# A change to a kernel

A Trainium2 kernel in raw Bass. Each change is traced through the code before it is run; then its result is given, and at the end why.

## The inputs

From the reference program:

~~~python
kernel_name = 'mk_conv_attn_hybrid_d4_conv_nchw256_r2_ca5b5f'
~~~

The reference program's inputs, by name, type and shape:

~~~text
x: float32 [8, 128, 32, 32]
L0_conv_Wq: float32 [64, 128]
L0_conv_bq: float32 [64]
L0_conv_Wk: float32 [64, 128]
L0_conv_bk: float32 [64]
L0_conv_Wv: float32 [128, 128]
L0_conv_bv: float32 [128]
L0_conv_gamma: float32 [1]
L1_conv_weight: float32 [1, 128, 1, 1]
L1_conv_bias: float32 [1, 128, 1, 1]
L2_attn_kln_weight: float32 [8, 1, 16]
L2_attn_kln_bias: float32 [8, 1, 16]
L2_attn_vln_weight: float32 [8, 1, 16]
L2_attn_vln_bias: float32 [8, 1, 16]
L2_ffn_Wr: float32 [128, 8]
L2_ffn_br: float32 [8]
L2_ffn_ln_g: float32 [8, 128]
L2_ffn_ln_b: float32 [8, 128]
L2_ffn_W1: float32 [8, 128, 512]
L2_ffn_b1: float32 [8, 512]
L2_ffn_W2: float32 [8, 512, 128]
L2_ffn_b2: float32 [8, 128]
L3_attn_w_qkv: float32 [384, 128]
L3_attn_b_qkv: float32 [384]
L3_attn_rel_pos: float32 [4, 63]
L3_attn_w_out: float32 [128, 128]
L3_attn_b_out: float32 [128]
L3_ffn_router_w: float32 [8, 128]
L3_ffn_w1: float32 [8, 341, 128]
L3_ffn_w2: float32 [8, 128, 341]
L3_ffn_w3: float32 [8, 341, 128]
~~~

## The kernel

This version passes the check below. Parts that the changes do not touch are left out, as marked.

~~~python
from contextlib import ExitStack
import concourse.bass as bass
from concourse import mybir
ALU = mybir.AluOpType
ACT = mybir.ActivationFunctionType
AX = mybir.AxisListType
F32 = mybir.dt.float32
F32R = mybir.dt.float32r
BF16 = mybir.dt.bfloat16
I32 = mybir.dt.int32
P = 128
B, C, N = 8, 128, 1024
NT = N // P
TT = B * NT
LAG = 4
CQ = C // 2
HALF = 512
class Tools:
    def __init__(self, nc, ctx):
        self.nc, self.ctx = nc, ctx
    def sbuf(self, name, shape, dtype=F32):
        return self.ctx.enter_context(self.nc.sbuf_tensor(name, shape, dtype))
    def psum(self, name, shape, dtype=F32):
        return self.ctx.enter_context(self.nc.psum_tensor(name, shape, dtype))
    def sem(self, name):
        return self.ctx.enter_context(self.nc.semaphore(name))
class RoomTools(Tools):
    def __init__(self, nc, ctx, room):
        super().__init__(nc, ctx)
        self.room, self.used = room, 0
# ... lines 31 to 41 left out
class ClearedTools(Tools):
    def __init__(self, nc, ctx):
        super().__init__(nc, ctx)
        self.sems = []
        ctx.callback(self.clear)
    def clear(self):
        self.nc.clear_and_free_semaphores(self.sems)
        self.nc.all_engine_barrier()
    def sem(self, name):
        self.sems.append(self.nc.alloc_semaphore(name))
        return self.sems[-1]
class Steps:
    def __init__(self, engine, sem):
        self.engine, self.sem, self.n, self.base, self.per = engine, sem, 0, 0, None
# ... lines 56 to 62 left out
    def did(self, instruction):
        instruction.then_inc(self.sem, 1)
        self.n += 1
    def settle(self):
        self.engine.wait_ge(self.sem, self.base + self.n)
    def then(self, instruction):
        self.did(instruction)
        self.settle()
def row_to_all(ap, parts=P):
    return ap.partition_broadcast(parts)
# ... lines 73 to 292 left out
GROUP = 32
WHITEN_STEPS = 5
WHITEN_EPS = 1e-05
# ... lines 296 to 489 left out
HC = C // HEADS2
TOKEN_EPS = 1e-05
HEAD_EPS = 1e-05
class TokenNorm:
    def __init__(self, t, tag, twice=False):
        self.bn = t.sbuf(f"{tag}norm_bn", [P, TT, 6])
        self.mean = t.sbuf(f"{tag}norm_mean", [P, TT])
        self.half = t.sbuf(f"{tag}norm_half", [P, TT])
        self.var = t.sbuf(f"{tag}norm_var", [P, TT])
        self.eps_var = t.sbuf(f"{tag}norm_eps_var", [P, TT])
        self.root = [t.sbuf(f"{tag}norm_root{i}", [P, TT]) for i in range(1 + twice)]
        self.rstd = t.sbuf(f"{tag}norm_rstd", [P, TT])
        self.stats_sem = t.sem(f"{tag}norm_stats")
        self.steps_sem = t.sem(f"{tag}norm_steps")
        self.asked = t.sem(f"{tag}norm_asked")
        self.rooted = t.sem(f"{tag}norm_rooted")
        self.asked_n = self.rooted_n = self.stats_n = 0
        self.steps = None
# ... lines 508 to 513 left out
    def run(self, dve, tokens, start=0, end=B):
# ... lines 515 to 559 left out
def linear_attention(nc, ins, ident, tokens):
    with ExitStack() as ctx:
# ... lines 562 to 585 left out
        GS = slice(256, 256 + C)
# ... lines 587 to 783 left out
E = 8
UNIT = 256
KT = UNIT // P
SEND = 4
BIG = 3.0e38
ROUND = 1.5 * 2.0 ** 23
PB = B // 2
PT = TT // 2
class Plan:
    def __init__(self, tiles, parts):
        self.tiles, self.parts, self.groups = tiles, parts, len(tiles)
        self.units = [(2 * n * P + E * (UNIT - 1)) // UNIT for n in tiles]
        self.first_tile, self.first_unit = ([sum(n[:g]) for g in range(self.groups + 1)] for n in (tiles, self.units))
        self.all_units = self.first_unit[-1]
        self.group_of = [g for g, n in enumerate(self.units) for _ in range(n)]
        assert all(n % SEND == 0 for n in tiles)
        assert [(self.first_tile[a], self.first_tile[b]) for a, b in parts] == [(0, PT), (PT, TT)]
    def of_groups(self, scratch):
        return [scratch[n][self.units[:g].count(n)] for g, n in enumerate(self.units)]
GELU_PLAN = Plan([16, 16, 32], [(0, 2), (2, 3)])
SILU_PLAN = Plan([32, 20, 12], [(0, 1), (1, 3)])
class Expert:
    def __init__(self, kind, width):
        self.gelu = kind == "gelu"
        self.width = width
        self.even = width + width % 2
        self.chunks = [(k, min(P, width - k)) for k in range(0, width, P)]
        self.products = 1 if self.gelu else 2
class PartNorm:
    def __init__(self, t, tag, twice, pieces):
        self.pieces = pieces
        self.bn = t.sbuf(f"{tag}norm_bn", [P, PT, 6])
        self.half = t.sbuf(f"{tag}norm_half", [P, PT])
        self.var = t.sbuf(f"{tag}norm_var", [P, PT])
        self.eps_var = t.sbuf(f"{tag}norm_eps_var", [P, PT])
        self.mean = t.sbuf(f"{tag}norm_mean", [P, TT])
        self.root = [t.sbuf(f"{tag}norm_root{i}", [P, TT]) for i in range(1 + twice)]
        self.rstd = t.sbuf(f"{tag}norm_rstd", [P, TT])
        self.shift = t.sbuf(f"{tag}norm_shift", [P, TT])
        self.stats_sem = t.sem(f"{tag}norm_stats")
        self.asked = t.sem(f"{tag}norm_asked")
        self.rooted = t.sem(f"{tag}norm_rooted")
        self.ready = t.sem(f"{tag}norm_ready")
    def tiles_of(self, piece):
        first, end = self.pieces[piece]
        return slice(first * NT, end * NT)
    def wait_ready(self, engine, b):
        engine.wait_ge(self.ready, 1 + [first <= b < end for first, end in self.pieces].index(True))
# ... lines 832 to 871 left out
class Route:
    def __init__(self, t, kind, plan, by_vector, router, rbias, ident, tokens, normed, gates, places, owners, tag, pieces, brief, held=()):
        self.kind, self.plan, self.router, self.rbias, self.ident = kind, plan, router, rbias, ident
        self.tokens, self.normed, self.gates, self.places, self.owners = tokens, normed, gates, places, owners
        self.share = by_vector
        self.logits = t.sbuf(f"{tag}logits", [P, PT, E])
        self.work = t.sbuf(f"{tag}work", [P, PT, E])
        self.masks = [t.sbuf(f"{tag}mask{i}", [P, PT, E]) for i in range(2)]
        self.best = [t.sbuf(f"{tag}best{i}", [P, PT]) for i in range(2)]
        self.first = t.sbuf(f"{tag}first", [P, PT])
        self.rank = t.sbuf(f"{tag}rank", [P, E])
        self.rank_i = t.sbuf(f"{tag}rank_i", [P, E], I32)
        self.chosen = t.sbuf(f"{tag}chosen", [P, E * PT], BF16)
        self.upper = t.sbuf(f"{tag}upper", [P, P], BF16)
        self.ones = t.sbuf(f"{tag}ones", [P, P], BF16)
        self.ones_row = t.sbuf(f"{tag}ones_row", [P, E * PT])
        self.count = t.sbuf(f"{tag}count", [P, E * PT])
        self.before = t.sbuf(f"{tag}before", [P, E * PT])
        most = max(b - a for a, b in plan.parts)
        self.total, self.running, self.padded, self.ends, self.shift = (
            t.sbuf(f"{tag}{name}", [P, most, E]) for name in ("total", "running", "padded", "ends", "shift"))
        self.slot_i = t.sbuf(f"{tag}slot_i", [1, max(plan.units)], I32)
        self.slot_f = t.sbuf(f"{tag}slot_f", [1, max(plan.units)])
        self.passed = t.sbuf(f"{tag}passed", [1, max(plan.units), E])
        self.owner_f = t.sbuf(f"{tag}owner_f", [1, plan.all_units])
        self.slot_no = t.sbuf(f"{tag}slot_no", [P, PT, 2])
        self.part_i = [t.sbuf(f"{tag}part{i}", [P, PT, 2], I32) for i in range(2)]
        self.held = {part: t.sbuf(f"{tag}ahead{part}", [P, E * PT]) for part in held}
        self.norm = PartNorm(brief, tag, kind.gelu, pieces)
        self.uT = [brief.sbuf(f"{tag}uT{i}", [P, N]) for i in range(2)]
        self.constants = t.sem(f"{tag}constants")
        self.pool_steps = t.sem(f"{tag}pool_steps")
        self.steps_sem = t.sem(f"{tag}steps")
        self.by_vector = t.sem(f"{tag}by_vector")
        self.by_scalar = t.sem(f"{tag}by_scalar")
        self.turn_ready = t.sem(f"{tag}turn_ready")
        self.uT_ready = t.sem(f"{tag}uT_ready")
        self.score_ready = t.sem(f"{tag}score_ready")
        self.score_taken = t.sem(f"{tag}score_taken")
        self.exp_asked = t.sem(f"{tag}exp_asked")
        self.exp_done = t.sem(f"{tag}exp_done")
        self.chosen_ready = t.sem(f"{tag}chosen_ready")
        self.counted = t.sem(f"{tag}counted")
        self.placed = t.sem(f"{tag}placed")
        self.owned = t.sem(f"{tag}owned")
        self.steps = None
        self.turn, self.score, self.ahead, self.totals = ([None, None] for _ in range(4))
    def use(self, part, turn, score, ahead, totals):
        self.turn[part], self.score[part], self.ahead[part], self.totals[part] = turn, score, ahead, totals
# ... lines 921 to 945 left out
    def score_batch(self, pe, b):
# ... lines 947 to 953 left out
        done.then_inc(self.score_ready, 1)
    def count_part(self, pe, part):
        pe.wait_ge(self.constants, 1)
        pe.wait_ge(self.chosen_ready, part + 1)
        pe.matmul(self.ahead[part][:, 0:E * PT], self.upper[:, :], self.chosen[:, :], start=True, stop=True
                  ).then_inc(self.counted, 1)
        pe.matmul(self.totals[part][:, 0:E * PT], self.ones[:, :], self.chosen[:, :], start=True, stop=True
                  ).then_inc(self.counted, 1)
    def normalise_by_scalar(self, act, b):
        norm = self.norm
        norm.wait_ready(act, b)
        for j in range(self.share[b // PB], NT):
            at = b * NT + j
            done = act.activation(self.normed[:, at, :], self.tokens[:, at, :], ACT.Identity,
                                  bias=norm.shift[:, at:at + 1], scale=norm.rstd[:, at:at + 1])
        done.then_inc(self.by_scalar, 1)
    def take_turned(self, act, b):
        act.wait_ge(self.turn_ready, b + 1)
        if b >= 2:
            act.wait_ge(self.score_ready, b - 1)
        for h in range(2):
            done = act.activation(self.uT[b % 2][:, HALF * h:HALF * h + HALF],
                                  self.turn[b // PB][b % len(self.turn[b // PB])][h][:, :], ACT.Copy)
        done.then_inc(self.uT_ready, 1)
    def exponents(self, act, part):
        act.wait_ge(self.exp_asked, part + 1)
        act.activation(self.work[:, :, :], self.work[:, :, :], ACT.Exp).then_inc(self.exp_done, 1)
        act.activation(self.best[1][:, :], self.best[1][:, :], ACT.Exp).then_inc(self.exp_done, 1)
    def normalise_by_vector(self, dve, b):
        norm = self.norm
        for j in range(self.share[b // PB]):
            at = b * NT + j
            done = dve.tensor_scalar(self.normed[:, at, :], self.tokens[:, at, :], norm.mean[:, at:at + 1],
                                     norm.rstd[:, at:at + 1], ALU.subtract, ALU.mult)
        done.then_inc(self.by_vector, 1)
    def take_scores(self, dve, b):
        dve.wait_ge(self.score_ready, b + 1)
        banks = self.score[b // PB]
        j = b % PB * NT
        dve.tensor_copy(self.logits[:, j:j + NT, :],
                        banks[b % len(banks)][:, 0:NT * E].rearrange("p (j e) -> p j e", e=E)
                        ).then_inc(self.score_taken, 1)
    def take_totals(self, dve, part):
        dve.wait_ge(self.counted, 2 * part + 2)
        self.steps.then(dve.tensor_copy(self.count[:, :], self.totals[part][:, 0:E * PT]))
    def take_ahead(self, dve, part):
        self.steps.then(dve.tensor_copy(self.held[part][:, :], self.ahead[part][:, 0:E * PT]))
    def adjust(self, dve, steps, part):
        logits, over_e = self.logits, [P, PT, E]
        dve.wait_ge(self.score_taken, (part + 1) * PB)
        steps.then(dve.tensor_tensor(logits[:, :, :], logits[:, :, :],
                                     self.norm.root[1][:, PT * part:PT * part + PT].unsqueeze(2).to_broadcast(over_e),
                                     ALU.mult))
        steps.then(dve.tensor_tensor(logits[:, :, :], logits[:, :, :],
                                     self.rbias[:, :].unsqueeze(1).to_broadcast(over_e), ALU.add))
    def place(self, dve, steps, part):
        for _ in self.place_in_pieces(dve, steps, part):
            pass
    def place_in_pieces(self, dve, steps, part):
        kind, norm, masks, best, plan = self.kind, self.norm, self.masks, self.best, self.plan
        logits, work, first, before, count = self.logits, self.work, self.first, self.before, self.count
        over_e = [P, PT, E]
        ranks = self.rank[:, :].unsqueeze(1).to_broadcast(over_e)
        flat = lambda x: x.rearrange("p a b -> p (a b)")
        groups = range(*plan.parts[part])
        tile0, tile1 = PT * part, PT * part + PT
        all_tiles = slice(tile0, tile1)
        tiles_of = [slice(plan.first_tile[g] - tile0, plan.first_tile[g + 1] - tile0) for g in groups]
        of_group = lambda x, i: x[:, E * tiles_of[i].start:E * tiles_of[i].stop].rearrange("p (e t) -> p t e", e=E)
        G = len(groups)
        total, running, padded, ends, shift = (
            x[:, 0:G, :] for x in (self.total, self.running, self.padded, self.ends, self.shift))
        dve.wait_ge(self.constants, 1)
        dve.wait_ge(self.score_taken, (part + 1) * PB)
        if kind.gelu and part not in self.held:
            self.adjust(dve, steps, part)
            yield
        for r in range(2):
            steps.then(dve.tensor_reduce(best[r][:, :], logits[:, :, :] if r == 0 else work[:, :, :],
                                         AX.X, ALU.max))
            steps.then(dve.tensor_tensor(masks[r][:, :, :], logits[:, :, :] if r == 0 else work[:, :, :],
                                         best[r][:, :].unsqueeze(2).to_broadcast(over_e), ALU.is_ge))
            yield
            steps.then(dve.tensor_tensor(masks[r][:, :, :], masks[r][:, :, :], ranks, ALU.mult))
            steps.then(dve.tensor_reduce(first[:, :], masks[r][:, :, :], AX.X, ALU.max))
            yield
            steps.then(dve.tensor_tensor(masks[r][:, :, :], masks[r][:, :, :],
                                         first[:, :].unsqueeze(2).to_broadcast(over_e), ALU.is_equal))
            if r == 0:
                steps.then(dve.scalar_tensor_tensor(out=work[:, :, :], in0=masks[0][:, :, :], scalar=-BIG,
                                                    in1=logits[:, :, :], op0=ALU.mult, op1=ALU.add))
                yield
        for i, tiles in enumerate(tiles_of):
            done = dve.tensor_tensor(of_group(self.chosen, i), masks[0][:, tiles, :], masks[1][:, tiles, :],
                                     ALU.add)
        done.then_inc(self.chosen_ready, 1)
        steps.did(dve.tensor_tensor(work[:, :, :], logits[:, :, :],
                                    best[0][:, :].unsqueeze(2).to_broadcast(over_e), ALU.subtract))
        dve.tensor_tensor(best[1][:, :], best[1][:, :], best[0][:, :], ALU.subtract).then_inc(self.exp_asked, 1)
        yield
        if part in self.held:
            yield
        else:
            self.take_totals(dve, part)
        steps.did(dve.tensor_tensor_scan(before[:, :], self.ones_row[:, :], count[:, :], 0.0, ALU.mult, ALU.add))
        for i in range(G):
            steps.did(dve.tensor_reduce(total[:, i, :], of_group(count, i).rearrange("p t e -> p e t"), AX.X,
                                        ALU.add))
        steps.settle()
        yield
        steps.did(dve.tensor_tensor_scan(flat(running), self.ones_row[:, 0:G * E], flat(total), 0.0,
                                         ALU.mult, ALU.add))
        steps.then(dve.tensor_scalar(flat(padded), flat(total), (UNIT - 1) / 2.0, 1.0 / UNIT, ALU.add, ALU.mult))
        steps.then(dve.tensor_scalar(flat(padded), flat(padded), ROUND, None, ALU.add))
        steps.then(dve.tensor_scalar(flat(padded), flat(padded), -ROUND, float(UNIT), ALU.add, ALU.mult))
        for i in range(G):
            steps.did(dve.tensor_tensor_scan(ends[:, i, :], self.ones_row[:, 0:E], padded[:, i, :], 0.0,
                                             ALU.mult, ALU.add))
        steps.settle()
        yield
        steps.did(dve.tensor_tensor(flat(shift), flat(ends), flat(padded), ALU.subtract))
        steps.did(dve.tensor_tensor(flat(total), flat(running), flat(total), ALU.subtract))
        steps.then(dve.tensor_tensor(before[:, :], before[:, :], count[:, :], ALU.subtract))
        steps.did(dve.tensor_tensor(flat(shift), flat(shift), flat(total), ALU.subtract))
        steps.then(dve.tensor_tensor(before[:, :], before[:, :], self.held.get(part, self.ahead[part])[:, 0:E * PT], ALU.add))
        yield
        for i, g in enumerate(groups):
            steps.did(dve.tensor_tensor(of_group(before, i), of_group(before, i),
                                        shift[:, i, :].unsqueeze(1).to_broadcast([P, plan.tiles[g], E]), ALU.add))
        steps.settle()
        dve.wait_ge(self.exp_done, 2 * part + 2)
        if not kind.gelu:
            steps.then(dve.tensor_reduce(first[:, :], work[:, :, :], AX.X, ALU.add))
        for r in range(2):
            for i, tiles in enumerate(tiles_of):
                steps.did(dve.tensor_tensor(work[:, tiles, :], masks[r][:, tiles, :], of_group(before, i),
                                            ALU.mult))
            steps.settle()
            steps.then(dve.tensor_reduce(self.slot_no[:, :, r], work[:, :, :], AX.X, ALU.add))
            yield
        places = self.places[:, all_tiles, :].rearrange("p a b -> p (a b)")
        part_i = [flat(x[:, :, :]) for x in self.part_i]
        steps.then(dve.tensor_copy(part_i[0], flat(self.slot_no[:, :, :])))
        steps.did(dve.tensor_scalar(places, part_i[0], -UNIT, None, ALU.bitwise_and))
        steps.did(dve.tensor_scalar(part_i[1], part_i[0], P - 1, 1, ALU.bitwise_and, ALU.logical_shift_left))
        steps.settle()
        steps.then(dve.tensor_scalar(part_i[0], part_i[0], 7, UNIT // P - 1, ALU.logical_shift_right,
                                     ALU.bitwise_and))
        steps.then(dve.tensor_tensor(places, places, part_i[1], ALU.bitwise_or))
        dve.tensor_tensor(places, places, part_i[0], ALU.bitwise_or).then_inc(self.placed, 1)
        yield
        for i, g in enumerate(groups):
            n = plan.units[g]
            at = slice(plan.first_unit[g], plan.first_unit[g + 1])
            steps.then(dve.tensor_tensor(self.passed[:, 0:n, :],
                                         ends[0:1, i, :].unsqueeze(1).to_broadcast([1, n, E]),
                                         self.slot_f[:, 0:n].unsqueeze(2).to_broadcast([1, n, E]), ALU.is_le))
            steps.then(dve.tensor_reduce(self.owner_f[:, at], self.passed[:, 0:n, :], AX.X, ALU.add))
            steps.then(dve.tensor_scalar(self.owner_f[:, at], self.owner_f[:, at], float(E - 1), None, ALU.min))
            dve.tensor_copy(self.owners[:, at], self.owner_f[:, at]).then_inc(self.owned, 1)
            dve.wait_ge(self.owned, g + 1)
            yield
        gates = self.gates[:, all_tiles, :]
        if kind.gelu:
            steps.then(dve.tensor_scalar(best[0][:, :], best[1][:, :], 1.0, None, ALU.add))
        else:
            steps.then(dve.scalar_tensor_tensor(out=best[0][:, :], in0=first[:, :], scalar=1e-09,
                                                in1=best[1][:, :], op0=ALU.mult, op1=ALU.add))
            steps.then(dve.tensor_scalar(best[0][:, :], best[0][:, :], 1.0, None, ALU.add))
        steps.then(dve.reciprocal(best[0][:, :], best[0][:, :]))
        steps.did(dve.tensor_copy(gates[:, :, 0], best[0][:, :]))
        steps.did(dve.tensor_tensor(gates[:, :, 1], best[1][:, :], best[0][:, :], ALU.mult))
        steps.settle()
def send_group(pool, plan, g, normed, places, sorted_rows, sent, pauses=True):
    for at in range(plan.first_tile[g], plan.first_tile[g + 1]):
        for r in range(2):
            pool.indirect_dma_start(
                out=sorted_rows[g], out_offset=bass.IndirectOffsetOnAxis(ap=places[:, at, r:r + 1], axis=0),
                in_=normed[:, at, :], in_offset=None).then_inc(sent[g], 16)
        if at % 2 == 1 and pauses:
            pool.wait_ge(sent[g], (at + 1 - plan.first_tile[g]) * 2 * 16)
class Units:
    TO_UP, TO_DOWN, COUNT = 2, 4, 7
    def __init__(self, t, kind, plan, sent, w_up, w_down, up_bias, down_bias, ident, tokens, normed, gates, places, owners,
                 sorted_rows, sorted_results, tag, banks, adds, brief=None):
        brief = brief or t
        self.plan, self.sent, self.adds = plan, sent, adds
        self.NU = plan.all_units
        self.STEPS = self.NU + self.TO_DOWN
        self.kind, self.w_up, self.w_down, self.up_bias, self.down_bias = kind, w_up, w_down, up_bias, down_bias
        self.ident, self.tokens, self.normed, self.gates, self.places = ident, tokens, normed, gates, places
        self.owners, self.sorted_rows, self.sorted_results = owners, sorted_rows, sorted_results
        self.row_units = [x.rearrange("(u p k) c -> u p (k c)", p=P, k=KT) for x in sorted_rows]
        self.result_units = [x.rearrange("(u p k) c -> u p (k c)", p=P, k=KT) for x in sorted_results]
        chunks = len(kind.chunks)
        self.fetch = [t.sbuf(f"{tag}fetch{i}", [P, SEND, 2, C]) for i in range(2)]
        self.xq = [brief.sbuf(f"{tag}xq{i}", [P, KT, C]) for i in range(4)]
        self.yq = [brief.sbuf(f"{tag}yq{i}", [P, KT, C]) for i in range(4)]
        self.xT = [[brief.sbuf(f"{tag}xT_{part}{i}", [P, UNIT], F32R) for part in ("high", "low")] for i in range(2)]
        self.w_now = [brief.sbuf(f"{tag}w_now{i}", [P, 2 * kind.products, kind.even], F32R) for i in range(2)]
        self.b_now = [brief.sbuf(f"{tag}b_now{i}", [P, chunks]) for i in range(4)] if kind.gelu else None
        self.silu = None if kind.gelu else brief.sbuf(f"{tag}silu", [P, chunks, UNIT])
        self.hT = [brief.sbuf(f"{tag}hT{i}", [P, chunks, UNIT]) for i in range(2)]
        pair = [x[:, :].rearrange("p (m c) -> p m c", m=2) for x in banks]
        if kind.gelu:
            self.up = [[pair[2 * i + k] for k in range(2)] for i in range(2)]
            self.turned, self.down = [banks[4], banks[5]], [banks[6], banks[7]]
        else:
            self.up = [[pair[3 * i + k] for k in range(3)] for i in range(2)]
            self.turned, self.down = [banks[6]] * 2, [banks[7]] * 2
        self.alone = 0 if kind.gelu else 1
        self.fetched = [t.sem(f"{tag}fetched{i}") for i in range(2)]
        self.x_loaded = [t.sem(f"{tag}x_loaded{i}") for i in range(4)]
        self.y_stored = [t.sem(f"{tag}y_stored{i}") for i in range(4)]
        self.stepped = t.sem(f"{tag}stepped")
        self.x_high = t.sem(f"{tag}x_high")
        self.xT_ready = t.sem(f"{tag}xT_ready")
        self.w_ready = t.sem(f"{tag}w_ready")
        self.silu_ready = None if kind.gelu else t.sem(f"{tag}silu_ready")
        self.hT_ready = t.sem(f"{tag}hT_ready")
        self.y_ready = t.sem(f"{tag}y_ready")
        self.added = t.sem(f"{tag}added")
        self.added_both = t.sem(f"{tag}added_both")
        self.tiles_added = 0
    def bring(self, pool, groups):
        places, fetch, fetched = self.places, self.fetch, self.fetched
        plan = self.plan
        def fetch_group(g):
            for i in range(4):
                pool.wait_ge(self.y_stored[i], 16 * len(range(i, plan.first_unit[g + 1], 4)))
            for n in range(plan.first_tile[g] // SEND, plan.first_tile[g + 1] // SEND):
                if n >= 2:
                    pool.wait_ge(self.added_both, (n - 1) * SEND)
                for i in range(SEND):
                    for r in range(2):
                        pool.indirect_dma_start(
                            out=fetch[n % 2][:, i, r, :], out_offset=None, in_=self.sorted_results[g],
                            in_offset=bass.IndirectOffsetOnAxis(ap=places[:, n * SEND + i, r:r + 1], axis=0)
                            ).then_inc(fetched[n % 2], 16)
                    if i % 2 == 1:
                        pool.wait_ge(fetched[n % 2], (n // 2 * SEND + i + 1) * 2 * 16)
        for g in groups:
            fetch_group(g)
    def wait_for_stores(self, engine):
        for i in range(4):
            engine.wait_ge(self.y_stored[i], 16 * len(range(i, self.NU, 4)))
    def sync(self, sp):
        plan, NU = self.plan, self.NU
        def load(u):
            g = plan.group_of[u]
            if u == plan.first_unit[g]:
                sp.wait_ge(self.sent[g], 2 * plan.tiles[g] * 16)
            if u >= 4:
                sp.wait_ge(self.stepped, u - 3)
            sp.dma_start(self.xq[u % 4][:, :, :].rearrange("p k c -> p (k c)"), self.row_units[g][u - plan.first_unit[g]]
                         ).then_inc(self.x_loaded[u % 4], 16)
        def store(u):
            g = plan.group_of[u]
            sp.wait_ge(self.y_ready, u + 1)
            sp.dma_start(self.result_units[g][u - plan.first_unit[g]], self.yq[u % 4][:, :, :].rearrange("p k c -> p (k c)")
                         ).then_inc(self.y_stored[u % 4], 16)
        for u in range(NU):
            load(u)
            if u >= self.TO_DOWN + 4:
                store(u - self.TO_DOWN - 4)
        for u in range(NU - self.TO_DOWN - 4, NU):
            store(u)
        for i in range(4):
            sp.wait_ge(self.y_stored[i], 16 * len(range(i, NU, 4)))
    def tensor(self, pe, route=None):
        kind, chunks, up, w_now, xT, hT = self.kind, self.kind.chunks, self.up, self.w_now, self.xT, self.hT
        turned, down, alone = self.turned, self.down, self.alone
        xT_ready, hT_ready, y_ready = self.xT_ready, self.hT_ready, self.y_ready
        def product(out, left, right, part, columns):
            pe.matmul(out, left[:, part, columns], right[0][:, :], start=True, stop=False)
            pe.matmul(out, left[:, part, columns], right[1][:, :], start=False, stop=False)
            pe.matmul(out, left[:, part + 1, columns], right[0][:, :], start=False, stop=True)
        def go_up(u):
            i = u % 2
            pe.wait_ge(xT_ready, u + 1)
            pe.wait_ge(self.w_ready, u + 1)
            if u >= 2:
                pe.wait_ge(hT_ready, u - 1)
            for k, (at, width) in enumerate(chunks):
                for m in range(kind.products):
                    if kind.gelu:
                        out = up[i][k // 2][:, k % 2, :]
                    elif k < 2:
                        out = up[i][m][:, k, :]
                    else:
                        out = up[i][2][0:width, m, :]
                    product(out, w_now[i], xT[i], 2 * m, slice(at, at + width))
        def turn(u):
            pe.wait_ge(self.x_loaded[u % 4], (u // 4 + 1) * 16)
            if u >= 2 - alone:
                pe.wait_ge(xT_ready, u - 1 + alone)
            for k in range(KT):
                done = pe.transpose(turned[u % 2][:, P * k:P * k + P], self.xq[u % 4][:, k, :], self.ident[:, :])
            return done
        def go_down(u):
            if route and u == self.plan.first_unit[self.plan.parts[1][0]]:
                pe.wait_ge(route.owned, self.plan.groups)
            e = pe.value_load(self.owners[0:1, u:u + 1], min_val=0, max_val=E - 1)
            pe.wait_ge(hT_ready, u + 1)
            if u >= 2 - alone:
                pe.wait_ge(y_ready, u - 1 + alone)
            for k in range(KT):
                for i, (_, width) in enumerate(chunks):
                    done = pe.matmul(down[u % 2][:, P * k:P * k + C], hT[u % 2][0:width, i, P * k:P * k + P],
                                     self.w_down[0:width, bass.ds(e, 1), i, :].rearrange("p a c -> p (a c)"),
                                     start=(i == 0), stop=(i == len(chunks) - 1))
            return done
        for s in range(self.STEPS):
            if 0 <= s - self.TO_UP < self.NU:
                go_up(s - self.TO_UP)
            if s < self.NU:
                done = turn(s)
            if route and s == self.COUNT:
                pe.wait_ge(y_ready, s - self.TO_DOWN)
                route.count_part(pe, 1)
            if s >= self.TO_DOWN:
                done = go_down(s - self.TO_DOWN)
            done.then_inc(self.stepped, 1)
    def scalar(self, act, route=None):
        kind, chunks, up, xT, hT, silu = self.kind, self.kind.chunks, self.up, self.xT, self.hT, self.silu
        def take_x_high(u):
            act.activation(xT[u % 2][0][:, :], self.turned[u % 2][:, 0:UNIT], ACT.Copy).then_inc(self.x_high, 1)
        def act_hidden(u):
            i = u % 2
            act.wait_ge(self.w_ready, u + 1)
            if kind.gelu:
                for k in range(len(chunks)):
                    done = act.activation(hT[i][:, k, :], up[i][k // 2][:, k % 2, :], ACT.Gelu,
                                          bias=self.b_now[u % 4][:, k:k + 1])
                done.then_inc(self.hT_ready, 1)
                return
            if u >= 1:
                act.wait_ge(self.hT_ready, u)
            act.activation(silu[:, 0:2, :], up[i][0][:, :, :], ACT.Silu).then_inc(self.silu_ready, 1)
            width = chunks[2][1]
            act.activation(silu[0:width, 2, :], up[i][2][0:width, 0, :], ACT.Silu).then_inc(self.silu_ready, 1)
        for s in range(self.STEPS - 1):
            act.wait_ge(self.stepped, s + 1)
            if s < self.NU:
                take_x_high(s)
            if 0 <= s - self.TO_UP < self.NU:
                act_hidden(s - self.TO_UP)
            if route and s == self.COUNT:
                route.exponents(act, 1)
    def vector(self, dve, route=None):
        kind, chunks, up, w_now, xT, hT, silu = (self.kind, self.kind.chunks, self.up, self.w_now, self.xT, self.hT,
                                                 self.silu)
        def take_weights(u):
            i = u % 2
            if kind.gelu and u >= 4:
                dve.wait_ge(self.hT_ready, u - 3)
            e = dve.value_load(self.owners[0:1, u:u + 1], min_val=0, max_val=E - 1)
            if kind.gelu:
                dve.tensor_copy(self.b_now[u % 4][:, :], self.up_bias[:, bass.ds(e, 1), :].rearrange("p a k -> p (a k)"))
            dve.tensor_copy(w_now[i][:, :, :].rearrange("p m h -> p (m h)"),
                            self.w_up[:, bass.ds(e, 1), :, :].rearrange("p a m h -> p (a m h)")
                            ).then_inc(self.w_ready, 1)
            return e
        def take_x_low(u):
            i = u % 2
            dve.wait_ge(self.x_high, u + 1)
            dve.tensor_tensor(xT[i][1][:, :], self.turned[i][:, 0:UNIT], xT[i][0][:, :].bitcast(F32), ALU.subtract
                              ).then_inc(self.xT_ready, 1)
        def gate_hidden(u):
            i = u % 2
            dve.wait_ge(self.silu_ready, u * 2 + 1)
            dve.tensor_tensor(hT[i][:, 0:2, :], silu[:, 0:2, :], up[i][1][:, :, :], ALU.mult)
            width = chunks[2][1]
            dve.wait_ge(self.silu_ready, u * 2 + 2)
            dve.tensor_tensor(hT[i][0:width, 2, :], silu[0:width, 2, :], up[i][2][0:width, 1, :], ALU.mult
                              ).then_inc(self.hT_ready, 1)
        def take_down(u, e):
            if u >= 4:
                dve.wait_ge(self.y_stored[u % 4], u // 4 * 16)
            product = self.down[u % 2][:, 0:KT * C].rearrange("p (k c) -> p k c", k=KT)
            if kind.gelu:
                bias = self.down_bias[:, bass.ds(e, 1), :].to_broadcast([P, KT, C])
                dve.tensor_tensor(self.yq[u % 4][:, :, :], product, bias, ALU.add).then_inc(self.y_ready, 1)
            else:
                dve.tensor_copy(self.yq[u % 4][:, :, :], product).then_inc(self.y_ready, 1)
        adds = {}
        for start, g in self.adds:
            for i, n in enumerate(range(self.plan.first_tile[g], self.plan.first_tile[g + 1])):
                at = start + i // SEND * 7 // 2 + i % SEND // 2
                if at < self.STEPS:
                    adds.setdefault(at, []).append(n)
        experts = {}
        placing = route.place_in_pieces(dve, route.steps, 1) if route else iter(())
        for s in range(self.STEPS):
            dve.wait_ge(self.stepped, s + 1)
            if route and s == self.COUNT:
                route.take_totals(dve, 1)
            if s >= self.TO_DOWN:
                take_down(s - self.TO_DOWN, experts.pop(s - self.TO_DOWN))
            if route and s == self.COUNT:
                dve.wait_ge(self.x_high, s + 1)
                route.take_ahead(dve, 1)
            if s < self.NU:
                take_x_low(s)
                experts[s] = take_weights(s)
            if not kind.gelu and 0 <= s - self.TO_UP < self.NU:
                gate_hidden(s - self.TO_UP)
            for n in adds.get(s, ()):
                self.add_result(dve, n)
            next(placing, None)
    def add_result(self, dve, n):
        tokens, gates, fetch = self.tokens, self.gates, self.fetch
        assert n == self.tiles_added
        self.tiles_added += 1
        part, i = n // SEND, n % SEND
        if i == 0:
            dve.wait_ge(self.fetched[part % 2], (part // 2 + 1) * 2 * SEND * 16)
        for r in range(2):
            if r == 1:
                dve.wait_ge(self.added, n + 1)
            done = dve.scalar_tensor_tensor(
                out=tokens[:, n, :], in0=fetch[part % 2][:, i, r, :], scalar=gates[:, n, r:r + 1],
                in1=tokens[:, n, :], op0=ALU.mult, op1=ALU.add)
            if r == 0:
                done.then_inc(self.added, 1)
            else:
                done.then_inc(self.added_both, 1)
    def add_until(self, dve, end):
        while self.tiles_added < end:
            self.add_result(dve, self.tiles_added)
class GeluSetup:
    def __init__(self, t, ins, ident, w_up, w_down, up_bias, down_bias, router, rbias, width):
        self.ins, self.ident, self.w_up, self.w_down = ins, ident, w_up, w_down
        self.up_bias, self.down_bias, self.router, self.rbias = up_bias, down_bias, router, rbias
        self.chunks = width // P
        self.raw = t.sbuf("g_raw_up", [P, E, width])
        self.scale = t.sbuf("g_scale", [P, E])
        self.shift = t.sbuf("g_shift", [P, E])
        self.bias = t.sbuf("g_bias", [E * self.chunks, P])
        self.loaded = [t.sem(f"g_loaded{i}") for i in range(4)]
        self.bias_turned = t.sem("g_bias_turned")
        self.bias_taken = t.sem("g_bias_taken")
        self.highs = t.sem("g_highs")
    def sync(self, sp):
        ins, loaded = self.ins, self.loaded
        sp.dma_start(self.router[:, :], ins["L2_ffn_Wr"]).then_inc(loaded[3], 16)
        sp.dma_start(self.rbias[:, :], row_to_all(ins["L2_ffn_br"])).then_inc(loaded[3], 16)
        sp.dma_start(self.shift[:, :], ins["L2_ffn_ln_b"].rearrange("e c -> c e"), allow_slow_non_contiguous=True
                     ).then_inc(loaded[0], 16)
        sp.dma_start(self.scale[:, :], ins["L2_ffn_ln_g"].rearrange("e c -> c e"), allow_slow_non_contiguous=True
                     ).then_inc(loaded[0], 16)
        sp.dma_start(self.raw[:, :, :], ins["L2_ffn_W1"].rearrange("e c h -> c e h")).then_inc(loaded[0], 16)
        sp.dma_start(self.bias[:, :], ins["L2_ffn_b1"].rearrange("e (k p) -> (e k) p", p=P)).then_inc(loaded[1], 16)
        sp.dma_start(self.w_down[:, :, :, :].rearrange("p e k c -> p (e k) c"),
                     ins["L2_ffn_W2"].rearrange("e (k p) c -> p (e k) c", p=P)).then_inc(loaded[2], 16)
        sp.dma_start(self.down_bias[:, :, :].rearrange("p e c -> p (e c)"),
                     row_to_all(ins["L2_ffn_b2"].rearrange("e c -> (e c)"))).then_inc(loaded[2], 16)
    def tensor(self, pe, bank, _):
        rows = E * self.chunks
        pe.wait_ge(self.loaded[1], 16)
        pe.matmul(bank[:, 0:rows], self.bias[:, :], self.ident[0:rows, 0:rows], start=True, stop=False)
        pe.wait_ge(self.loaded[0], 48)
        for e in range(E):
            for k in range(self.chunks):
                j = e * self.chunks + k
                done = pe.matmul(bank[:, j:j + 1], self.raw[:, e, P * k:P * k + P], self.shift[:, e:e + 1],
                                 start=False, stop=(j == rows - 1))
        done.then_inc(self.bias_turned, 1)
        pe.wait_ge(self.bias_taken, 1)
    def scalar(self, act, bank, _):
        act.wait_ge(self.loaded[0], 48)
        for e in range(E):
            act.activation(self.w_up[:, e, 0, :], self.raw[:, e, :], ACT.Identity, scale=self.scale[:, e:e + 1]
                           ).then_inc(self.highs, 1)
        act.wait_ge(self.bias_turned, 1)
        act.activation(self.up_bias[:, :, :].rearrange("p e k -> p (e k)"), bank[:, 0:E * self.chunks], ACT.Copy
                       ).then_inc(self.bias_taken, 1)
    def vector(self, dve):
        for e in range(E):
            dve.wait_ge(self.highs, e + 1)
            dve.scalar_tensor_tensor(out=self.w_up[:, e, 1, :], in0=self.raw[:, e, :], scalar=self.scale[:, e:e + 1],
                                     in1=self.w_up[:, e, 0, :].bitcast(F32), op0=ALU.mult, op1=ALU.subtract)
WINDOW = 32
SHIFT = WINDOW // 2
HEADS3 = 4
HD = C // HEADS3
CW = HALF // WINDOW
MASKED = -1.0e30
PARTS = 96
class Weights:
    def __init__(self, t):
        self.room = t.sbuf("weights", [P, E * (4 * 342 + 3 * C)])
    def of_gelu(self, width):
        flat = self.room
        ends = [2 * E * width, 3 * E * width, 3 * E * width + E * C]
        up, down, bias = (flat[:, a:b] for a, b in zip([0] + ends, ends))
        return (up.bitcast(F32R).rearrange("p (e m h) -> p e m h", e=E, m=2),
                down.rearrange("p (e k c) -> p e k c", e=E, c=C), bias.rearrange("p (e c) -> p e c", e=E))
    def of_silu(self, kind):
        size = E * 4 * kind.even
        up, down = self.room[:, 0:size], self.room[:, size:size + E * len(kind.chunks) * C]
        return (up.bitcast(F32R).rearrange("p (e m h) -> p e m h", e=E, m=4),
                down.rearrange("p (e k c) -> p e k c", e=E, c=C))
class WindowTables:
    def __init__(self, t, ins, ident):
        self.ins, self.ident = ins, ident
        self.rows = t.sbuf("w_rows", [P, 4, C])
        self.wT = t.sbuf("w_wT", [P, 4, C])
        self.qbias = t.sbuf("w_qbias", [P, 3])
        self.obias = [t.sbuf(f"w_obias{i}", [PARTS, C]) for i in range(2)]
        self.obias_part = [t.sbuf(f"w_obias_part{i}", [PARTS, C], BF16) for i in range(3)]
        self.obias_sum = t.sbuf("w_obias_sum", [PARTS, 4, C], BF16)
        self.ones = t.sbuf("w_ones", [PARTS, P], BF16)
        self.toeplitz = t.sbuf("w_toeplitz", [P, WINDOW])
        self.bias = t.sbuf("w_bias", [P, WINDOW])
        self.last_bias = t.sbuf("w_last_bias", [P, CW, WINDOW])
        self.loaded = t.sem("w_loaded")
        self.obias_cleared = t.sem("w_obias_cleared")
        self.obias_steps = t.sem("w_obias_steps")
        self.turned = t.sem("w_turned")
        self.weights_ready = t.sem("w_weights_ready")
        self.table_ready = t.sem("w_table_ready")
        self.last_copied = t.sem("w_last_copied")
        self.masks_ready = t.sem("w_masks_ready")
        self.loads = 7 + 3 + HEADS3
    def sync(self, sp):
        ins, loaded = self.ins, self.loaded
        for i in range(3):
            sp.dma_start(self.rows[:, i, :], ins["L3_attn_w_qkv"][P * i:P * i + P, :]).then_inc(loaded, 16)
            sp.dma_start(self.qbias[:, i:i + 1],
                         ins["L3_attn_b_qkv"][P * i:P * i + P].rearrange("(c a) -> c a", a=1)).then_inc(loaded, 16)
        sp.dma_start(self.rows[:, 3, :], ins["L3_attn_w_out"]).then_inc(loaded, 16)
        sp.wait_ge(self.obias_cleared, 1)
        for row in range(0, PARTS, 32):
            sp.dma_start(self.obias[0][row:row + 1, :], ins["L3_attn_b_out"].rearrange("(a c) -> a c", a=1)
                         ).then_inc(loaded, 16)
        rel = ins["L3_attn_rel_pos"]
        for h in range(HEADS3):
            windows = bass.AP(tensor=rel.tensor, offset=h * (2 * WINDOW - 1), ap=[[1, WINDOW], [1, WINDOW]])
            sp.dma_start(self.toeplitz[WINDOW * h:WINDOW * h + WINDOW, :], windows).then_inc(loaded, 16)
    def tensor(self, pe, bank):
        pe.wait_ge(self.loaded, 16 * self.loads)
        for i in range(4):
            done = pe.transpose(bank[:, P * i:P * i + P], self.rows[:, i, :], self.ident[:, :])
        done.then_inc(self.turned, 1)
        pe.wait_ge(self.weights_ready, 1)
    def scalar(self, act, bank):
        act.wait_ge(self.loaded, 16 * self.loads)
        act.activation(self.qbias[:, 0:1], self.qbias[:, 0:1], ACT.Copy, scale=HD ** -0.5)
        act.wait_ge(self.turned, 1)
        act.activation(self.wT[:, :, :].rearrange("p i c -> p (i c)"), bank[:, :], ACT.Copy
                       ).then_inc(self.weights_ready, 1)
    def split_bias(self, pool):
        steps = Steps(pool, self.obias_steps)
        (rest, less), part, total = self.obias, self.obias_part, self.obias_sum
        steps.did(pool.memset(total[:, :, :], 0.0))
        steps.then(pool.tensor_copy(part[0][:, :], rest[:, :]))
        steps.then(pool.tensor_tensor(less[:, :], rest[:, :], part[0][:, :], ALU.subtract))
        steps.then(pool.tensor_copy(part[1][:, :], less[:, :]))
        steps.then(pool.tensor_tensor(rest[:, :], less[:, :], part[1][:, :], ALU.subtract))
        steps.then(pool.tensor_copy(part[2][:, :], rest[:, :]))
        for i in range(3):
            row = slice(32 * i, 32 * i + 1)
            steps.did(pool.tensor_copy(total[row, :, :], part[i][row, :].unsqueeze(1).to_broadcast([1, 4, C])))
        steps.settle()
    def gpsimd(self, pool):
        last_bias = self.last_bias
        pool.memset(self.obias[0][:, :], 0.0).then_inc(self.obias_cleared, 1)
        pool.memset(self.ones[:, :], 1.0)
        pool.wait_ge(self.loaded, 16 * self.loads)
        self.split_bias(pool)
        for q in range(WINDOW):
            done = pool.tensor_copy(self.bias[:, q:q + 1], self.toeplitz[:, WINDOW - 1 - q:WINDOW - q])
        done.then_inc(self.table_ready, 1)
        pool.wait_ge(self.table_ready, 1)
        pool.tensor_copy(last_bias[:, :, :], self.bias[:, :].unsqueeze(1).to_broadcast([P, CW, WINDOW])
                         ).then_inc(self.last_copied, 1)
        pool.wait_ge(self.last_copied, 1)
        for h in range(HEADS3):
            part = slice(WINDOW * h, WINDOW * h + WINDOW)
            pool.affine_select(out=last_bias[part, CW - 1, SHIFT:], in_=last_bias[part, CW - 1, SHIFT:],
                               compare_op=ALU.is_ge, fill=MASKED, base=-SHIFT,
                               pattern=[[0, WINDOW - SHIFT]], channel_multiplier=1).then_inc(self.masks_ready, 1)
            pool.affine_select(out=last_bias[part, CW - 1, 0:SHIFT], in_=last_bias[part, CW - 1, 0:SHIFT],
                               compare_op=ALU.is_ge, fill=MASKED, base=SHIFT - 1,
                               pattern=[[0, SHIFT]], channel_multiplier=-1).then_inc(self.masks_ready, 1)
        pool.wait_ge(self.masks_ready, 2 * HEADS3)
class WindowAttention:
    def __init__(self, t, tag, tables, tokens, first, end, banks, spare, share=None):
        self.tables, self.tokens, self.first, self.end = tables, tokens, first, end
        self.n = end - first
        self.norm = TokenNorm(t, tag)
        flat = spare.rearrange("p t c -> p (t c)")
        room, used = flat.shape[1], 0
        def take(name, width):
            nonlocal used
            if used + width > room:
                return t.sbuf(tag + name, [P, width])[:, :]
            used += width
            return flat[:, used - width:used]
        self.uT = [take(f"uT{i}", N + SHIFT) for i in range(2)]
        self.u = take("u", N).rearrange("p (j c) -> p j c", c=C)
        self.qT = [take(f"qT{i}", HALF) for i in range(2)]
        self.oT = [take(f"oT{i}", SHIFT + N) for i in range(2)]
        self.kT = [take(f"kT{i}", HALF) for i in range(2)]
        self.vs = [t.sbuf(f"{tag}vs{i}", [P, HALF]) for i in range(4)]
        shared = RoomTools(t.nc, t.ctx, share) if share is not None else t
        self.logit = [shared.sbuf(f"{tag}logit{i}", [P, CW, WINDOW]) for i in range(2)]
        self.top = [t.sbuf(f"{tag}top{i}", [P, CW]) for i in range(2)]
        self.total = [t.sbuf(f"{tag}total{i}", [P, CW]) for i in range(2)]
        self.pT = [shared.sbuf(f"{tag}pT{i}", [P, HALF]) for i in range(2)]
        self.turn, self.proj = banks[0:2], banks[2:5]
        self.score, self.mixed, self.result = banks[5:8]
        self.u_ready = t.sem(f"{tag}u_ready")
        self.turn_ready = t.sem(f"{tag}turn_ready")
        self.uT_ready = t.sem(f"{tag}uT_ready")
        self.result_ready = t.sem(f"{tag}result_ready")
        self.result_taken = t.sem(f"{tag}result_taken")
        self.proj_ready = t.sem(f"{tag}proj_ready")
        self.q_taken = t.sem(f"{tag}q_taken")
        self.k_taken = t.sem(f"{tag}k_taken")
        self.v_taken = t.sem(f"{tag}v_taken")
        self.score_ready = t.sem(f"{tag}score_ready")
        self.score_taken = t.sem(f"{tag}score_taken")
        self.pre_steps = t.sem(f"{tag}pre_steps")
        self.shifted = t.sem(f"{tag}shifted")
        self.exp_done = t.sem(f"{tag}exp_done")
        self.post_steps = t.sem(f"{tag}post_steps")
        self.pT_ready = t.sem(f"{tag}pT_ready")
        self.mixed_ready = t.sem(f"{tag}mixed_ready")
        self.mixed_taken = t.sem(f"{tag}mixed_taken")
    def tensor(self, pe, banks_free, setup=None, route=None):
# ... lines 1586 to 1648 left out
        def step(b, h):
# ... lines 1650 to 1652 left out
            if route and (b, h) == (0, 1):
                pe.wait_ge(self.uT_ready, 2)
                route.count_part(pe, 0)
            if h == 0 and b >= 2:
                give(b - 2, 0)
# ... lines 1658 to 1700 left out
        def exponent(b, h):
            act.wait_ge(self.shifted, b * 2 + h + 1)
            act.activation(self.logit[h][:, :, :], self.logit[h][:, :, :], ACT.Exp).then_inc(self.exp_done, 1)
# ... lines 1704 to 1846 left out
def gelu_and_first_half(nc, ins, ident, tokens, tables, weights, router_next, sorted_rows, sorted_results):
    kind, plan = Expert("gelu", 512), GELU_PLAN
    W = kind.width
    group_rows, group_results = (plan.of_groups(x) for x in (sorted_rows, sorted_results))
    with ExitStack() as ctx:
# ... lines 1852 to 1861 left out
        with ExitStack() as routing:
# ... lines 1863 to 1884 left out
            def _(pe):
# ... lines 1886 to 1893 left out
                route.score_batch(pe, PB)
                route.count_part(pe, 0)
                route.turn_batch(pe, PB + 2)
                route.score_batch(pe, PB + 1)
# ... lines 1898 to 1948 left out
        spare = slice(KT * P, KT * P + E * PT)
        route.use(1, None, None, banks[4 + units.COUNT % 2][:, spare], banks[6 + units.COUNT % 2][:, spare])
        following = Expert("silu", 341)
        silu_setup = SiluSetup(t, ins, ident, *weights.of_silu(following), router_next, following, window.turn)
# ... lines 1953 to 1967 left out
        def _(pe):
            units.tensor(pe, route=route)
            window.tensor(pe, ((units.hT_ready, units.NU), (units.xT_ready, units.NU), (units.y_ready, units.NU)),
                          setup=silu_setup)
        @block.scalar
# ... lines 1973 to 1980 left out
class SiluSetup:
    ITEMS = 1 + 3 * E
    def __init__(self, t, ins, ident, w_up, w_down, router, kind, banks):
        self.ins, self.ident, self.kind, self.banks = ins, ident, kind, banks
        self.w_up, self.w_down, self.router = w_up, w_down, router
        self.at_last, self.rest = kind.chunks[-1]
        self.K = len(kind.chunks) - 1
        size = E * (self.K + 1) * C
        flat = [t.sbuf(f"s_raw{i}", [P, size])[:, :] for i in range(2)]
        self.raw = [x.rearrange("p (e k c) -> p e k c", e=E, c=C) for x in flat]
        self.raw_down = flat[0][:, 0:E * kind.width].rearrange("p (e h) -> p e h", e=E)
        self.raw_router = t.sbuf("s_raw_router", [E, C])
        self.loaded = [t.sem(f"s_loaded{i}") for i in range(4)]
        self.cleared = t.sem("s_cleared")
        self.turned = t.sem("s_turned")
        self.highs = t.sem("s_highs")
        self.lows = t.sem("s_lows")
        self.copied = t.sem("s_copied")
# ... lines 1999 to 2021 left out
    def turn(self, pe, item):
        K, ident = self.K, self.ident
        bank = self.banks[item % 2]
        self.bank_free(pe, max(0, item - 1))
        if item == 0:
            pe.wait_ge(self.loaded[3], 16)
            pe.transpose(bank[:, 0:E], self.raw_router[:, :], ident[0:E, 0:E]).then_inc(self.turned, 1)
            return
        m, e = (item - 1) // E, (item - 1) % E
        pe.wait_ge(self.loaded[m], 16 if m == 2 else 16 * (K + 1))
        for k in range(K):
            part = self.raw_down[:, e, P * k:P * k + P] if m == 2 else self.raw[m][:, e, k, :]
            pe.transpose(bank[:, P * k:P * k + P], part, ident[:, :])
        if m == 2:
            done = pe.transpose(bank[0:self.rest, P * K:P * K + P], self.raw_down[:, e, self.at_last:], ident[:, :])
        else:
            width = self.kind.even - self.at_last
            done = pe.transpose(bank[:, self.at_last:self.kind.even], self.raw[m][0:width, e, K, :],
                                ident[0:width, 0:width])
        done.then_inc(self.turned, 1)
# ... lines 2042 to 2061 left out
    def items_at(self, b, h, late):
        at = 2 * (4 * b + 2 * h + late - 2)
        return [i for i in (at, at + 1) if 0 <= i < self.ITEMS]
    def items_until(self, b, h):
        return min(self.ITEMS, max(0, 2 * (4 * b + 2 * h)))
class StoreImages:
    HALVES = 2 * B
    def __init__(self, t, ident, tokens, out, banks, spare):
        self.ident, self.tokens, self.banks = ident, tokens, banks
        self.image = out.rearrange("b c h w -> b c (h w)")
        flat = spare[:, :, :].rearrange("p t c -> p (t c)")
        self.plane = [flat[:, HALF * i:HALF * i + HALF] for i in range(self.HALVES)]
        self.turned = t.sem("oturned")
        self.plane_ready = t.sem("plane_ready")
        self.stored = t.sem("stored")
# ... lines 2077 to 2178 left out
INPUTS = ['x', 'L0_conv_Wq', 'L0_conv_bq', 'L0_conv_Wk', 'L0_conv_bk', 'L0_conv_Wv', 'L0_conv_bv',
# ... lines 2180 to 2192 left out
            def _(pool):
                make_identity(pool, Steps(pool, made), ident[:, :])
# ... lines 2195 to 2208 left out
def kernel(**inputs):
# ... lines 2210 to 2214 left out
    for name in INPUTS:
        a = np.ascontiguousarray(inputs[name])
        arrays[f"in_{name}"] = a
        ins[name] = nc.dram_tensor(f"in_{name}", a.shape, mybir.dt.from_np(a.dtype), kind="ExternalInput").ap()
    out = nc.dram_tensor("out", (B, C, 32, 32), F32, kind="ExternalOutput").ap()
# ... lines 2220 to 2222 left out
    sorted_rows, sorted_results = ({n: [nc.dram_tensor(f"sorted_{what}{n}_{i}", (n * UNIT, C), F32, kind="Internal").ap()
# ... lines 2224 to 2229 left out
~~~

## The check

Each version is built for the chip and then run in the instruction-level simulator with its race detector on. The run must end, and the outputs must be finite and agree with the reference within bounds. A version can fail by a data race, a semaphore race, a deadlock, NaN or inf, wrong values, a read of memory that it has not written, or a refusal by the build. The simulator fills memory that was never written with NaN and refuses most reads of bytes that still belong to an earlier tile.

## Change 1, to the kernel above

~~~diff
--- before.py
+++ after.py
@@ -1133,7 +1133,7 @@
         if at % 2 == 1 and pauses:
             pool.wait_ge(sent[g], (at + 1 - plan.first_tile[g]) * 2 * 16)
 class Units:
-    TO_UP, TO_DOWN, COUNT = 2, 4, 7
+    TO_UP, TO_DOWN, COUNT = 2, 4, 4
     def __init__(self, t, kind, plan, sent, w_up, w_down, up_bias, down_bias, ident, tokens, normed, gates, places, owners,
                  sorted_rows, sorted_results, tag, banks, adds, brief=None):
         brief = brief or t
@@ -1269,7 +1269,8 @@
             if s < self.NU:
                 done = turn(s)
             if route and s == self.COUNT:
-                pe.wait_ge(y_ready, s - self.TO_DOWN)
+                if s > self.TO_DOWN:
+                    pe.wait_ge(y_ready, s - self.TO_DOWN)
                 route.count_part(pe, 1)
             if s >= self.TO_DOWN:
                 done = go_down(s - self.TO_DOWN)
@@ -1360,6 +1361,7 @@
                 gate_hidden(s - self.TO_UP)
             for n in adds.get(s, ()):
                 self.add_result(dve, n)
+            next(placing, None)
             next(placing, None)
     def add_result(self, dve, n):
         tokens, gates, fetch = self.tokens, self.gates, self.fetch
~~~

### Trace

1. The diff, hunk by hunk.
 - `COUNT` goes from 7 to 4. It sets the step at which `count_part(pe, 1)`, `exponents(act, 1)`, `take_totals(dve, 1)` and `take_ahead(dve, 1)` run, and the banks in `route.use(1, ...)`: `banks[4 + 4 % 2]` and `banks[6 + 4 % 2]`, so 4 and 6 in place of 5 and 7.
 - The `y_ready` wait before `count_part` is skipped when `s` is 4.
 - A second `next(placing, None)` runs in each step of `Units.vector`, so two pieces of `place_in_pieces` run per step.

2. PSUM at the new step. `spare` is columns 256 to 256 + 8*32 = 512, in bounds. Does the `ahead` matmul meet a reader of bank 4? `turn(4)` writes bank 4 after `pe.wait_ge(xT_ready, u - 1 + alone)`, that is 3, so `take_x_low(2)` and the `x_high` it followed are over. The next ACT read, `take_x_high(4)`, needs `stepped` 5, which follows both count matmuls. The Trainium skill's PSUM page says a start flag clears the has-written bits of a whole bank by quadrant, not its data. The transposes in bank 4 are complete and nothing accumulates there afterwards, so they stay intact.

3. Bank 6 and the skipped wait. For s = 4 the old value is 4 - 4 = 0, which waits for nothing. `count_part` is the first Units write to bank 6, and `go_down(0)` follows it on PE in program order, which the TensorE page gives for matmul completion. `take_down(0)` waits for `stepped` 5. The next write to bank 6, `go_down(2)` at s = 6, waits for `y_ready` 1, issued by DVE after `take_totals` has settled. Bank 4 is rewritten by `turn(6)`, which waits for `xT_ready` 5; that comes from `take_x_low(4)`, after `take_ahead` has settled. DVE against ACT on bank 4 is closed by `dve.wait_ge(self.x_high, s + 1)`.

4. Can PE stall on `chosen_ready` 2? Pieces of `place_in_pieces` for part 1, which is in `held` because `take_ahead` indexes `self.held[part]`:
 - piece 1: r = 0 maximum and `is_ge`
 - piece 2: rank product and `first`
 - piece 3: `is_equal` and masking of `work`
 - pieces 4 and 5: the same for r = 1
 - piece 6: `is_equal`, `chosen` with `chosen_ready`, `exp_asked`
 - piece 7: resumes and meets the bare `yield` under `if part in self.held:`
 - piece 8: `tensor_tensor_scan(before, ones_row, count, ...)` and the reductions of `count` into `total`.
 With two per step, s = 0 runs 1 and 2, s = 1 runs 3 and 4, s = 2 runs 5 and 6. `chosen_ready` therefore arrives after `stepped` 3, before PE needs it at s = 4. No cycle there.

5. When does piece 8 run against `take_totals`? The old schedule ran piece 6 at s = 5, 7 at s = 6, `take_totals` at the start of s = 7 and piece 8 at its end. The bare `yield` filled exactly that gap. Now s = 3 runs pieces 7 and 8, while `if route and s == self.COUNT: route.take_totals(dve, 1)` runs at s = 4. Piece 8 has no wait for `counted`; the `else` arm with `take_totals` is skipped for a held part. So `before` and `total` are built from whatever `count` held earlier.

6. What does `count` hold? It is one buffer per Route, and the part 0 path through `place_in_pieces` fills it with `self.take_totals(dve, part)`. The call for part 0 is in left-out lines, but `count_part(pe, 0)` is printed in the routing block. The stale values are thus finite per-tile counts of the other half of the tokens. DVE's own accesses are settled by `steps`, so no engine race arises from this.

7. The consequence. At s = 4 `count` becomes part 1's, then pieces 9 and 10 run. Piece 9 forms `running`, `padded` and `ends` from part 0's `total`. Piece 10 does `before - count`, an old inclusive prefix minus a new count, then adds `held`. For a tile with old count 30 and new count 34, its slots start 4 below the end of the preceding tile, so two tokens share a row and one overwrites the other. Unit ownership from `ends` also follows the wrong totals. A first tile of expert 0 with too few old counts even yields a negative slot, which could surface as an out-of-bounds index.

8. Remaining place: `exponents` at s = 4 follows `exp_asked` from s = 2, and piece 11 at s = 5 waits `exp_done` 4, which ACT supplies after `stepped` 5. No hang.

9. Weighing: the stale `count` in piece 8 is certain on every schedule. Misplaced and colliding token rows make finite but wrong expert results. An out-of-range index or colliding DMA writes to one row are possible earlier symptoms that depend on the data. The forecast is wrong values.

Verdict before the run: it gives wrong values (chance of passing: 3 in 100).

### Result

The version failed with a data race.

~~~text
RaceCondition: Single-core race (core 0)
WRITE(sorted_rows39_0) without proper synchronization with prior op WRITE(sorted_rows39_0) that updates gx_sent2 to 16, but this WRITE only waited on gx_sent2 >= 0 since its last clear or decrement (46 increments before that are not counted). Both are SDMA packets (numbered per (queue, engine) ring, over the whole run, in the order their producers registered them): prior is packet #98 on SWDGE queue 0 (qPoolDynamic) engine 14; current is packet #100 on SWDGE queue 0 (qPoolDynamic) engine 0: different SDMA engines of one queue, and nothing but a waited semaphore orders packets across engines. R [cut]
Prior Instruction I-4590 :  PL DMACopy out=[dt.float32@sorted_rows39_0_set:[[128, 9984], [1, 128]]] in=[dt.float32@g_normed_set+4096:[[8192, 128], [1, 128]], dt.int32@g_places_set+64:[[128, 128], [1, 1]], R[Pool_last_index_4588]] queue=qPoolDynamic mode=Copy oob_is_err=True cce_op=AluOpType.bypass single_packet=False ant_dge_precooked=False  update:S[gx_sent2]+=16
Current Instruction I-4596 :  PL DMACopy out=[dt.float32@sorted_rows39_0_set:[[128, 9984], [1, 128]]] in=[dt.float32@g_normed_set+4224:[[8192, 128], [1, 128]], dt.int32@g_places_set+66:[[128, 128], [1, 1]], R[Pool_last_index_4594]] queue=qPoolDynamic mode=Copy oob_is_err=True cce_op=AluOpType.bypass single_packet=False ant_dge_precooked=False  update:S[gx_sent2]+=16
~~~

## Why change 1 failed

Another version passed the same check. Against the failing version:

~~~diff
--- before.py
+++ after.py
@@ -1133,7 +1133,7 @@
         if at % 2 == 1 and pauses:
             pool.wait_ge(sent[g], (at + 1 - plan.first_tile[g]) * 2 * 16)
 class Units:
-    TO_UP, TO_DOWN, COUNT = 2, 4, 4
+    TO_UP, TO_DOWN, COUNT = 2, 4, 3
     def __init__(self, t, kind, plan, sent, w_up, w_down, up_bias, down_bias, ident, tokens, normed, gates, places, owners,
                  sorted_rows, sorted_results, tag, banks, adds, brief=None):
         brief = brief or t
@@ -1266,12 +1266,11 @@
         for s in range(self.STEPS):
             if 0 <= s - self.TO_UP < self.NU:
                 go_up(s - self.TO_UP)
+            if route and s == self.COUNT:
+                pe.wait_ge(xT_ready, s - 1 + alone)
+                route.count_part(pe, 1)
             if s < self.NU:
                 done = turn(s)
-            if route and s == self.COUNT:
-                if s > self.TO_DOWN:
-                    pe.wait_ge(y_ready, s - self.TO_DOWN)
-                route.count_part(pe, 1)
             if s >= self.TO_DOWN:
                 done = go_down(s - self.TO_DOWN)
             done.then_inc(self.stepped, 1)
~~~

The rule comes from the code: piece 8 of `place_in_pieces` must follow `take_totals`. For a held part its only spacing is the bare `yield`; it has no wait on `counted`. With two `next(placing, None)` per step, pieces 7 and 8 run at step 3, while `if route and s == self.COUNT:` fires at 4. So `before` and `total` come from the old `count`, and piece 10 subtracts the new one.

A tile then takes the rows from old prefix minus new count up to old prefix. Wherever a new count exceeds the old one, its rows overlap the preceding tile's. `g_places_set+64` and `+66` are tiles 32 and 33, slot 0, the first two tiles of the group with 32 tiles. `send_group` has no wait between them, so two scatters hit one row of `sorted_rows39_0` unordered.

Hunk 1, `COUNT` = 3, cures it: `take_totals` precedes pieces 7 and 8 in step 3. Hunk 2 makes that step safe: at 3 no `go_down` follows, so a count after `turn(3)` would not be covered by `stepped`, and ScalarE could read bank 5 during the `ahead` matmul.

A chip would be harmed: the Trainium skill's DMA page says nothing orders DMAs across engines without a semaphore, so which of the two tokens keeps the shared row is left open; in either order the other's row is lost, and unit ownership follows the wrong totals too.

The trace in hindsight. Steps 4 to 7 reached the cause, and their piece counts and overlap arithmetic recount correctly. Step 9 went wrong: it set "colliding DMA writes to one row" aside as a symptom that depends on the data and forecast wrong values. The order in which faults are met was not checked. `send_group` issues four scatters for two tiles and waits only under `if at % 2 == 1 and pauses:`, so an overlap between an even tile and the next odd one is unordered. A race detector meets that during the scatter, long before outputs are compared. Over 32 tiles and 8 experts, some count larger than its stale partner in such a pair is close to certain. The negative slot of step 7 stays possible, but the message does not show it. Steps 2, 3 and 8 hold for `COUNT` = 4. The trace named no separate second fault.

To carry over. When a change alters how many generator pieces run per step, recount which piece lands in the step where its input is taken. If wrong slots can collide, look for a wait between the scatters before forecasting wrong values, because the race is met first.
